# A change to a kernel

A Trainium2 kernel in Tile for eight cores. Each change is traced through the code before it is run; then its result is given, and at the end why.

## The inputs

From the reference program:

~~~python
kernel_name = 'mk_seq_preln_d1_jaxref_r8_c281ae'
~~~

The reference program's inputs, by name, type and shape, before any split over the cores:

~~~text
L0_attn_hidden_states: bfloat16 [16, 512, 128]
L0_attn_Wq: bfloat16 [128, 128]
L0_attn_bq: bfloat16 [128]
L0_attn_Wk: bfloat16 [128, 128]
L0_attn_bk: bfloat16 [128]
L0_attn_Wv: bfloat16 [128, 128]
L0_attn_bv: bfloat16 [128]
L0_attn_Wo: bfloat16 [128, 128]
L0_attn_bo: bfloat16 [128]
L0_attn_rel_bias: bfloat16 [32, 16]
L0_ffn_W1: bfloat16 [8, 128, 512]
L0_ffn_b1: bfloat16 [8, 512]
L0_ffn_W2: bfloat16 [8, 512, 128]
L0_ffn_b2: bfloat16 [8, 128]
L0_ffn_Wg: bfloat16 [128, 8]
L0_ffn_bg: bfloat16 [8]
~~~

## The kernel

This version passes the check below.

~~~python
import ml_dtypes
import numpy as np
from concourse import mybir
F32 = mybir.dt.float32
BF16 = mybir.dt.bfloat16
I32 = mybir.dt.int32
U32 = mybir.dt.uint32
ALU = mybir.AluOpType
ACT = mybir.ActivationFunctionType
P = 128
NB = 2
S = 512
D = 128
H = 16
HD = 8
E = 8
F = 512
KT = 4
G = 4
NBUCK = 32
BW = 188
WLEN = 320
BUCKET_START = [0, 1, 2, 3, 4, 5, 6, 7, 8, 9, 10, 11, 12, 13, 14, 15, 16, 18, 20, 21, 23, 25, 27, 30,
                32, 35, 39, 42, 46, 50, 54, 59]
KROWS = 15
BAND_LO, BAND_HI = 1e-11, 1e11
REC_LO, REC_HI = 1e-30, 1e17
CW = P + 8 + WLEN + 2 * KT * E
SCALE = float(1.0 / np.sqrt(HD))
EPS = 1e-5
W = "L0_attn_"
X = "L0_ffn_"
def input_shard_spec():
    return {"L0_attn_hidden_states": (("core_a", "core_b", "hbm"), None, None)}
def constants():
    ident = np.eye(P, dtype=np.float32)
    row = np.arange(P) % 32
    pos = np.arange(S)
    mk = np.zeros((P, S), np.float32)
    mq = np.zeros((P, S), np.float32)
    mk[row < 8] = 1.0
    mq[row < 8] = 1.0
    for m in range(3):
        for base in (8, 11):
            mk[row == base + m] = (pos // P == m + 1).astype(np.float32)
            mq[row == base + m] = (pos < P * (m + 1)).astype(np.float32)
    mk[row == 14] = 1.0
    cols = np.zeros((P, 8), np.float32)
    cols[:, 0] = (row >= 8) & (row < 11)
    cols[:, 1] = (row >= 11) & (row < 14)
    cols[:, 2] = row == 14
    cols[:, 3] = (row >= 8) & (row < 14)
    onehot = np.zeros((P, WLEN), np.float32)
    for xx in range(WLEN):
        rp = max(xx - 127, 0)
        bk = max(i for i in range(NBUCK) if BUCKET_START[i] <= rp)
        onehot[bk, xx] += 1.0
        onehot[NBUCK - 1, xx] -= 1.0
    iota = np.tile(np.arange(E, dtype=np.float32), (P, KT))
    half = np.tile(np.where(np.arange(E) % 2 == 0, 1.0, 0.5), (P, KT))
    return np.concatenate([ident, cols, onehot, iota, half, mk, mq], axis=1).astype(ml_dtypes.bfloat16)
def kernel(tc, ins, outs):
    nc = tc.nc
    out = outs[0]
    x_in = ins[W + "hidden_states"]
    v, sc, pe, gp = nc.vector, nc.scalar, nc.tensor, nc.gpsimd
    cnp = constants()
    ctab = nc.inline_tensor(cnp, name="consts")
    from contextlib import ExitStack
    with ExitStack() as st:
        cp = st.enter_context(tc.sbuf_pool(name="cp", bufs=1))
        wk = st.enter_context(tc.sbuf_pool(name="wk", bufs=2))
        big = st.enter_context(tc.psum_pool(name="big", bufs=3))
        small = st.enter_context(tc.psum_pool(name="small", bufs=2))
        dr = st.enter_context(tc.tile_pool(name="dr", bufs=1, space=nc_dram()))
        cs = cp.tile([P, CW], BF16, name="cs")
        masks = cp.tile([P, 2 * S], BF16, name="masks")
        x_sb = [cp.tile([P, KT, D], BF16, name=f"x{b}") for b in range(NB)]
        x_pm = [cp.tile([P, KT, D], BF16, name=f"xp{b}") for b in range(NB)]
        rb = cp.tile([NBUCK, H], BF16, name="rb")
        wqk = cp.tile([P, 2, D], BF16, name="wqk")
        bqk8 = cp.tile([8, 32], BF16, name="bqk8")
        wv = cp.tile([P, D], BF16, name="wv")
        wo = cp.tile([P, D], BF16, name="wo")
        rows = cp.tile([P, 2, D], BF16, name="rows")
        w10 = cp.tile([P, E, F], BF16, name="w10")
        wg0 = cp.tile([P, E], BF16, name="wg0")
        w1 = cp.tile([P, E, F], BF16, name="w1")
        w2 = cp.tile([P, E, KT, D], BF16, name="w2")
        wg = cp.tile([P, E], BF16, name="wg")
        b2 = cp.tile([E, D], BF16, name="b2")
        def load_x(b, hf, eng):
            eng.dma_start(out=x_sb[b][:, 2 * hf:2 * hf + 2, :],
                          in_=x_in[b].rearrange("(t p) d -> p t d", p=P)[:, 2 * hf:2 * hf + 2, :])
        load_x(0, 0, nc.sync)
        load_x(0, 1, nc.scalar)
        nc.sync.dma_start(out=cs[:], in_=ctab[:, 0:CW])
        nc.scalar.dma_start(out=rb[:], in_=ins[W + "rel_bias"][:, :])
        nc.scalar.dma_start(out=wqk[:, 0, :], in_=ins[W + "Wq"][:, :])
        nc.scalar.dma_start(out=wqk[:, 1, :], in_=ins[W + "Wk"][:, :])
        nc.sync.dma_start(out=bqk8[0:4, :], in_=ins[W + "bq"][:].rearrange("(g i) -> g i", g=G))
        nc.sync.dma_start(out=bqk8[4:8, :], in_=ins[W + "bk"][:].rearrange("(g i) -> g i", g=G))
        nc.sync.dma_start(out=masks[:], in_=ctab[:, CW:CW + 2 * S])
        ident = cs[:, 0:P]
        ccols = cs[:, P:P + 8]
        onehot = cs[0:NBUCK, P + 8:P + 8 + WLEN]
        o = P + 8 + WLEN
        iota = cs[:, o:o + KT * E].rearrange("p (t e) -> p t e", e=E)
        halfm = cs[:, o + KT * E:o + 2 * KT * E].rearrange("p (t e) -> p t e", e=E)
        mk = masks[:, 0:S]
        mq = masks[:, S:2 * S]
        sc.preload_act_table_set("exp_and_others")
        wpad = cp.tile([P, 2, G, P], BF16, name="wpad")
        gp.memset(wpad[:], 0.0)
        mhalf = cp.tile([P, KT], F32, name="mhalf")
        gp.memset(mhalf[:], -0.5)
        bpad = cp.tile([8, 4, 32], BF16, name="bpad")
        gp.memset(bpad[:], 0.0)
        va = [cp.tile([P, KT, H, 32], BF16, name=f"va{b}") for b in range(NB)]
        def vpad(b):
            gp.memset(va[b][:, :, :, HD:32], 0.0)
            gp.memset(va[b][:, :, :, HD:HD + 1], 1.0)
        rbx = cp.tile([NBUCK, G, 4, 32], BF16, name="rbx")
        gp.tensor_copy(out=rbx[:], in_=rb[:].rearrange("b (g i) -> b g i", g=G).unsqueeze(3).to_broadcast([NBUCK, G, 4, 32]))
        def pads():
            for t in range(2):
                gp.tensor_copy(out=wpad[:, t].rearrange("p g (i r) -> p g i r", r=32)[:, :, :, 0:HD],
                               in_=wqk[:, t].rearrange("p (g i j) -> p g i j", g=G, i=4))
            gp.tensor_copy(out=bpad[:, :, 0:HD], in_=bqk8[:].rearrange("a (i j) -> a i j", j=HD))
        eb = cp.tile([P, H, BW], BF16, name="eb")
        cvec = cp.tile([P, 2, G], F32, name="cvec")
        def relbias():
            wps = small.tile([H, WLEN], F32, name="sm")
            pe.matmul(wps[:], lhsT=rb[:], rhs=onehot, start=True, stop=True)
            wexp = cp.tile([H, WLEN], BF16, name="wexp")
            sc.activation(wexp[:], wps[:], ACT.Exp, scale=8.0)
            relb["wexp"] = wexp
            wdr = dr.tile([H, WLEN], BF16, name="wdr")
            nc.scalar.dma_start(out=wdr[:], in_=wexp[:])
            for q in range(4):
                (nc.sync if q % 2 else nc.scalar).dma_start(out=eb[:, 4 * q:4 * q + 4, :], in_=toep_ap(wdr, BW)[:, 4 * q:4 * q + 4, :])
        bad = cp.tile([P, 3], F32, name="bad")
        flag = [cp.tile([1, 1], I32, name=f"flag{b}") for b in range(NB)]
        ones = cp.tile([P, 1], F32, name="ones")
        def good(src, lo, hi, dst, shape):
            a = wk.tile(shape, F32, name="good")
            v.tensor_scalar(out=a[:], in0=src, scalar1=lo, scalar2=None, op0=ALU.is_ge)
            v.scalar_tensor_tensor(out=a[:], in0=src, scalar=hi, in1=a[:], op0=ALU.is_le, op1=ALU.mult)
            v.reduce_sum(out=dst, in_=a[:], axis=mybir.AxisListType.X)
            v.tensor_scalar(out=dst, in0=dst, scalar1=-1.0, scalar2=float(shape[1]), op0=ALU.mult, op1=ALU.add)
        def check_band():
            v.memset(bad[:], 0.0)
            v.memset(ones[:], 1.0)
            good(relb["wexp"][:], BAND_LO, BAND_HI, bad[0:H, 1:2], [H, WLEN])
        def check_sums(b):
            good(recs[:, b].rearrange("p t h -> p (t h)"), REC_LO, REC_HI, bad[:, 2 * b:2 * b + 1], [P, KT * H])
        def check_flag(b):
            ps = small.tile([1, 2], F32, name="sm")
            pe.matmul(ps[:], lhsT=ones[:], rhs=bad[:, b:b + 2], start=True, stop=True)
            tot = wk.tile([1, 1], F32, name="tot")
            v.reduce_sum(out=tot[:], in_=ps[:], axis=mybir.AxisListType.X)
            v.tensor_scalar(out=flag[b][:], in0=tot[:], scalar1=0.5, scalar2=None, op0=ALU.is_ge)
        relb = {}
        def columns():
            rps = small.tile([P, G, NBUCK], F32, name="sm")
            for g in range(G):
                pe.matmul(rps[:, g, :], lhsT=rbx[:, g].rearrange("b i r -> b (i r)"), rhs=ident[0:NBUCK, 0:NBUCK], start=True, stop=True)
            bps = small.tile([P, 2, G], F32, name="sm")
            pe.matmul(bps[:].rearrange("p t g -> p (t g)"), lhsT=bpad[:].rearrange("a i r -> a (i r)"), rhs=ident[0:8, 0:8], start=True, stop=True)
            ccf = cp.tile([P, 8], F32, name="ccf")
            v.tensor_copy(out=ccf[:], in_=ccols)
            cc = cp.tile([P, G], F32, name="cc")
            r31 = cp.tile([P, G], F32, name="r31")
            chi = cp.tile([P, G], BF16, name="chi")
            cl = cp.tile([P, G], F32, name="cl")
            v.tensor_scalar(out=r31[:], in0=rps[:, :, NBUCK - 1], scalar1=8.0 / SCALE, scalar2=None, op0=ALU.mult)
            v.tensor_scalar(out=cvec[:, 0, :], in0=bps[:, 0, :], scalar1=ccf[:, 3:4], scalar2=None, op0=ALU.add)
            v.scalar_tensor_tensor(out=cc[:], in0=rps[:, :, 0], scalar=8.0 / SCALE, in1=r31[:], op0=ALU.mult, op1=ALU.subtract)
            v.tensor_scalar(out=cvec[:, 1, :], in0=bps[:, 1, :], scalar1=ccf[:, 2:3], scalar2=None, op0=ALU.add)
            v.tensor_copy(out=chi[:], in_=cc[:])
            v.tensor_tensor(out=cl[:], in0=cc[:], in1=chi[:], op=ALU.subtract)
            v.scalar_tensor_tensor(out=cvec[:, 1, :], in0=chi[:], scalar=ccf[:, 0:1], in1=cvec[:, 1, :], op0=ALU.mult, op1=ALU.add)
            v.scalar_tensor_tensor(out=cvec[:, 1, :], in0=cl[:], scalar=ccf[:, 1:2], in1=cvec[:, 1, :], op0=ALU.mult, op1=ALU.add)
        def loads2():
            nc.sync.dma_start(out=wv[:], in_=ins[W + "Wv"][:, :])
            nc.sync.dma_start(out=rows[:, 0, :], in_=bc(ins[W + "bv"]))
            load_x(1, 0, nc.sync)
            load_x(1, 1, nc.sync)
        def loads3():
            nc.sync.dma_start(out=wo[:], in_=ins[W + "Wo"][:, :])
            nc.sync.dma_start(out=rows[:, 1, :], in_=bc(ins[W + "bo"]))
            nc.sync.dma_start(out=x_pm[0][:], in_=x_in[0].rearrange("(p t) d -> p t d", t=KT))
            nc.sync.dma_start(out=wg[:], in_=ins[X + "Wg"][:, :])
            nc.sync.dma_start(out=wg0[:], in_=ins[X + "Wg"][0:1, :].to_broadcast([P, E]))
            nc.sync.dma_start(out=b2[:], in_=ins[X + "b2"][:, :])
        def loadw1(q):
            es = slice(2 * q, 2 * q + 2)
            nc.sync.dma_start(out=w1[:, es, :], in_=ins[X + "W1"][es].rearrange("e d f -> d e f"))
            nc.sync.dma_start(out=w10[:, es, :], in_=ins[X + "W1"][es].rearrange("e d f -> d e f")[0:1].to_broadcast([P, 2, F]))
        def loadw2(e):
            nc.sync.dma_start(out=w2[:, e], in_=ins[X + "W2"][e].rearrange("(t p) d -> p t d", p=P))
        def loadxp1():
            nc.sync.dma_start(out=x_pm[1][:], in_=x_in[1].rearrange("(p t) d -> p t d", t=KT))
        def rstd_of(var, n, nm):
            y = wk.tile([P, n], F32, name="y" + nm)
            gp.tensor_scalar(out=y[:], in0=var, scalar1=EPS, scalar2=None, op0=ALU.add)
            gp.tensor_tensor(out=y[:], in0=y[:], in1=mhalf[:, 0:n], op=ALU.pow)
            return y
        def stats(src, nm):
            st6 = wk.tile([P, KT, 6], F32, name="st" + nm)
            mv = wk.tile([P, KT, 2], F32, name="mv" + nm)
            for t in range(KT):
                v.bn_stats(out=st6[:, t, :], in_=src[:, t, :])
            for t in range(KT):
                v.bn_aggr(out=mv[:, t, :], in_=st6[:, t, :])
            return mv, rstd_of(mv[:, :, 1], KT, nm)
        def transpose4(src, dst, add):
            tp = small.tile([P, KT, P], BF16, name="sm")
            for t in range(KT):
                pe.transpose(tp[:, t, :], src[:, t, :], ident)
            flat = tp[:].rearrange("p t q -> p (t q)")
            if add:
                v.tensor_scalar(out=dst, in0=flat, scalar1=add, scalar2=None, op0=ALU.add)
            else:
                v.tensor_copy(out=dst, in_=flat)
        xT = [cp.tile([P, S], BF16, name=f"xT{b}") for b in range(NB)]
        qa = [[cp.tile([P, S], BF16, name=f"qa{b}{g}") for g in range(G)] for b in range(NB)]
        ka = [[cp.tile([P, S], BF16, name=f"ka{b}{g}") for g in range(G)] for b in range(NB)]
        lnt = {}
        def ln1a(b):
            lnt[b] = stats(x_sb[b], "a")
        def ln1b(b):
            mv, y = lnt[b]
            xh = wk.tile([P, KT, D], BF16, name="xh")
            for t in range(KT):
                v.tensor_scalar(out=xh[:, t, :], in0=x_sb[b][:, t, :], scalar1=mv[:, t, 0:1], scalar2=y[:, t:t + 1],
                                op0=ALU.subtract, op1=ALU.mult)
            lnt[b] = xh
        def ln1c(b):
            transpose4(lnt[b], xT[b][:], None)
        def qk(b, g, t):
            ps = small.tile([P, S], F32, name="sm")
            pe.matmul(ps[:], lhsT=wpad[:, t, g, :], rhs=xT[b][:] if t == 0 else rev(xT[b], 0, KT), start=True, stop=True)
            dst, m = ((qa, mq), (ka, mk))[t]
            v.scalar_tensor_tensor(out=dst[b][g][:], in0=m, scalar=cvec[:, t, g:g + 1], in1=ps[:], op0=ALU.mult, op1=ALU.add)
        kz = [[cp.tile([P, S], BF16, name=f"kz{s}{o}") for o in range(2)] for s in range(2)]
        def kzero():
            for s in range(2):
                for o in range(2):
                    gp.memset(kz[1 - s][o][:], 0.0)
        def kspread(b, g):
            for i in range(4):
                nc.sync.dma_start(out=kz[g % 2][i % 2][32 * i:32 * i + 32, :], in_=ka[b][g][32 * i:32 * i + 32, :])
        xrev = [cp.tile([P, S], BF16, name=f"xr{b}") for b in range(NB)]
        def vrev(b):
            v.tensor_copy(out=xrev[b][:].rearrange("p (t k) -> p t k", k=P), in_=rev(xT[b], 0, KT))
        def vproj(b):
            ps = small.tile([P, KT, D], F32, name="sm")
            for t in range(KT):
                pe.matmul(ps[:, t, :], lhsT=xrev[b][:, t * P:(t + 1) * P], rhs=wv[:], start=True, stop=True)
            for t in range(KT):
                v.tensor_tensor(out=va[b][:, t, :, 0:HD], in0=ps[:, t, :].rearrange("p (h j) -> p h j", j=HD),
                                in1=rows[:, 0, :].rearrange("p (h j) -> p h j", j=HD), op=ALU.add)
        ctx = [cp.tile([P, KT, D], BF16, name=f"ctx{b}") for b in range(NB)]
        recs = cp.tile([P, NB, KT, H], F32, name="recs")
        ptiles = {}
        spsum = {}
        def score_mm(b, g, kt, pr):
            if kt == 0 and pr == 0:
                ptiles[b, g] = wk.tile([P, KT, 4, S], BF16, name="pt", bufs=3)
            ps = big.tile([P, 2, S], F32, name="bg")
            spsum[b, g, kt, pr] = ps
            for j in range(2):
                i = 2 * j + pr
                if b == 0 and g < 2:
                    pe.matmul(ps[:, j, :], lhsT=ka[b][g][32 * i:32 * i + KROWS, kt * P:(kt + 1) * P],
                              rhs=qa[b][g][32 * i:32 * i + KROWS, :], start=True, stop=True)
                else:
                    pe.matmul(ps[:, j, :], lhsT=kz[g % 2][pr][64 * j:64 * j + 64, kt * P:(kt + 1) * P],
                              rhs=qa[b][g][64 * j:64 * j + 64, :], start=True, stop=True)
        def score_exp(b, g, kt, pr):
            pt = ptiles[b, g]
            sc.activation(pt[:, kt, pr::2, :], spsum.pop((b, g, kt, pr))[:], ACT.Exp, scale=SCALE)
            if pr == 1:
                w = min(BW, S - kt * P)
                band = pt[:, kt, :, kt * P:kt * P + w]
                (v if (b, g) == (1, 3) and kt % 2 or b == 0 and kt == 3 else gp).tensor_tensor(out=band, in0=band, in1=eb[:, 4 * g:4 * g + 4, 0:w], op=ALU.mult)
        cus = {}
        def pva(b, g, hf):
            pt = ptiles[b, g]
            ps = small.tile([P, 2 * P], F32, name="sm")
            for kt in range(KT):
                for i in range(4):
                    pe.matmul(ps[32 * i:32 * i + 32, :], lhsT=va[b][:, kt, 4 * g + i, :], rhs=pt[:, kt, i, 2 * P * hf:2 * P * (hf + 1)],
                              start=(kt == 0), stop=(kt == KT - 1))
            cus[b, g, hf] = cu = wk.tile([P, 2 * P], BF16, name="cu")
            v.tensor_copy(out=cu[:], in_=ps[:])
        def pvb(b, g, hf):
            cu = cus.pop((b, g, hf))
            tp = small.tile([P, 2, 4, 32], BF16, name="sm")
            for t in range(2):
                pe.transpose(tp[:, t].rearrange("p i j -> p (i j)"), cu[:, t * P:(t + 1) * P], ident)
            rec = recs[:, b, 2 * hf:2 * hf + 2, 4 * g:4 * g + 4].unsqueeze(3)
            v.reciprocal(out=rec, in_=tp[:, :, :, HD:HD + 1])
            v.tensor_tensor(out=ctx[b][:, 2 * hf:2 * hf + 2, 32 * g:32 * g + 32].rearrange("p t (i j) -> p t i j", j=HD),
                            in0=tp[:, :, :, 0:HD], in1=rec.to_broadcast([P, 2, 4, HD]), op=ALU.mult)
        xb = [cp.tile([P, KT, D], F32, name=f"xb{b}") for b in range(NB)]
        xT2 = [cp.tile([P, S], BF16, name=f"xTT{b}") for b in range(NB)]
        comb = [cp.tile([P, KT, E], F32, name=f"comb{b}") for b in range(NB)]
        combh = [cp.tile([P, KT, E], F32, name=f"combh{b}") for b in range(NB)]
        acc = [cp.tile([P, KT, D], F32, name=f"acc{b}") for b in range(NB)]
        ob = [cp.tile([P, KT, D], BF16, name=f"ob{b}") for b in range(NB)]
        xh2 = [cp.tile([P, KT, D], BF16, name=f"xh2{b}") for b in range(NB)]
        def zero_rows():
            for b in range(NB):
                gp.memset(xh2[b][:, :, 0:1], 1.0)
        def xb_add(b):
            gp.tensor_tensor(out=xb[b][:], in0=x_pm[b][:], in1=rows[:, 1:2, :].to_broadcast([P, KT, D]), op=ALU.add)
        def w1fix(e):
            v.tensor_tensor(out=w1[:, e, :], in0=w1[:, e, :], in1=w10[:, e, :], op=ALU.subtract)
        def gatefix():
            v.tensor_tensor(out=wg[:], in0=wg[:], in1=wg0[:], op=ALU.subtract)
            nc.sync.dma_start(out=wg[0:1, :], in_=ins[X + "bg"][:].unsqueeze(0))
        def biasrow():
            nc.sync.dma_start(out=w1[0:1, :, :], in_=ins[X + "b1"][:, :].unsqueeze(0))
        def chain(b):
            T = {n: cp.tile(sh, dt, name=f"{n}{b}") for n, sh, dt in (
                ("cT", [P, S], BF16), ("lg", [P, KT, E], F32), ("mx", [P, KT, 8], F32), ("ix", [P, KT, 8], U32),
                ("df", [P, KT], F32), ("cbb", [P, KT, E], BF16), ("cbT", [E, KT, P], BF16))}
            def c0():
                transpose4(ctx[b], T["cT"][:], None)
            def c1():
                ps = small.tile([P, KT, D], F32, name="sm")
                for t in range(KT):
                    pe.matmul(ps[:, t, :], lhsT=T["cT"][:].rearrange("p (q t) -> p t q", t=KT)[:, t, :], rhs=wo[:], start=True, stop=True)
                v.tensor_tensor(out=acc[b][:], in0=ps[:], in1=xb[b][:], op=ALU.add)
            def c2():
                T["mv"], T["y"] = stats(acc[b], "b")
            def c4():
                for t in range(KT):
                    v.tensor_scalar(out=xh2[b][:, t, 1:D], in0=acc[b][:, t, 1:D], scalar1=T["mv"][:, t, 0:1], scalar2=T["y"][:, t:t + 1],
                                    op0=ALU.subtract, op1=ALU.mult)
            def c5():
                transpose4(xh2[b], xT2[b][:], None)
            def c6():
                ps = small.tile([P, KT, E], F32, name="sm")
                for t in range(KT):
                    pe.matmul(ps[:, t, :], lhsT=xT2[b][:, t * P:(t + 1) * P], rhs=wg[:], start=True, stop=True)
                lg = T["lg"]
                v.tensor_copy(out=lg[:], in_=ps[:])
                mx = T["mx"]
                ix = T["ix"]
                for t in range(KT):
                    v.max(out=mx[:, t, :], in_=lg[:, t, :])
                df = T["df"]
                v.tensor_tensor(out=df[:], in0=mx[:, :, 0], in1=mx[:, :, 1], op=ALU.subtract)
                for t in range(KT):
                    v.max_index(out=ix[:, t, :], in_max=mx[:, t, :], in_values=lg[:, t, :])
            def c7():
                th = wk.tile([P, KT], F32, name="th")
                sc.activation(th[:], T["df"][:], ACT.Tanh, scale=0.5)
                ixf = wk.tile([P, KT, 2], F32, name="ixf")
                v.tensor_copy(out=ixf[:], in_=T["ix"][:, :, 0:2])
                ww = wk.tile([P, KT, 2], F32, name="ww")
                v.tensor_scalar(out=ww[:, :, 0], in0=th[:], scalar1=0.5, scalar2=0.5, op0=ALU.mult, op1=ALU.add)
                v.tensor_scalar(out=ww[:, :, 1], in0=th[:], scalar1=-0.5, scalar2=0.5, op0=ALU.mult, op1=ALU.add)
                tmp = wk.tile([P, KT, E], F32, name="tmp")
                dsts = (comb[b], tmp)
                for k in range(2):
                    v.tensor_tensor(out=dsts[k][:], in0=iota, in1=ixf[:, :, k:k + 1].to_broadcast([P, KT, E]), op=ALU.is_equal)
                for k in range(2):
                    v.tensor_tensor(out=dsts[k][:], in0=dsts[k][:], in1=ww[:, :, k:k + 1].to_broadcast([P, KT, E]), op=ALU.mult)
                v.tensor_tensor(out=comb[b][:], in0=comb[b][:], in1=tmp[:], op=ALU.add)
                cbb = T["cbb"]
                v.tensor_copy(out=cbb[:], in_=comb[b][:])
                if b == 0:
                    v.tensor_tensor(out=combh[b][:], in0=comb[b][:], in1=halfm, op=ALU.mult)
            def c8():
                tp = small.tile([E, KT, P], BF16, name="sm")
                for t in range(KT):
                    pe.transpose(tp[:, t, :], T["cbb"][:, t, :], ident)
                cbT = T["cbT"]
                v.tensor_copy(out=cbT[:], in_=tp[:])
            def c9():
                ps2 = small.tile([P, KT, D], F32, name="sm")
                for t in range(KT):
                    pe.matmul(ps2[:, t, :], lhsT=T["cbT"][:, t, :], rhs=b2[:], start=True, stop=True)
                v.tensor_tensor(out=acc[b][:], in0=acc[b][:], in1=ps2[:], op=ALU.add)
            return [c0, c1, c2, c4, c5, c6, c7, c8, c9]
        atile = {}
        hps = {}
        def ffn_mm(b, t0, nt, e, c):
            n = min(KT, 8 // nt)
            if c == 0:
                atile[b, t0, e] = wk.tile([P, KT, nt * P], BF16, name="at", bufs=6)
            ps = big.tile([P, n, nt * P], F32, name="bg")
            hps[b, t0, e, c] = ps
            ffn_fill(ps, b, t0, nt, e, c)
        def ffn_fill(ps, b, t0, nt, e, c):
            n = min(KT, 8 // nt)
            for j in range(n):
                f = n * c + j
                pe.matmul(ps[:, j, :], lhsT=w1[:, e, f * P:(f + 1) * P], rhs=xT2[b][:, t0 * P:(t0 + nt) * P], start=True, stop=True)
        def ffn_act(b, t0, nt, e, c):
            n = min(KT, 8 // nt)
            a = atile[b, t0, e]
            ps = hps.pop((b, t0, e, c))
            dst = a[:, n * c:n * c + n, :]
            if e % 2 == 0 or b == 1:
                sc.activation(dst, ps[:], ACT.Silu if e % 2 else ACT.Gelu)
            else:
                th = wk.tile([P, n, nt * P], BF16, name="tanh")
                sc.activation(th[:], ps[:], ACT.Tanh, scale=0.5)
                v.scalar_tensor_tensor(out=dst, in0=th[:], scalar=1.0, in1=ps[:], op0=ALU.add, op1=ALU.mult)
        outps = {}
        def ffn_oa(b, t0, nt, e):
            a = atile.pop((b, t0, e))
            outps[b, t0, e] = ps = small.tile([P, nt, D], F32, name="sm")
            for t in range(nt):
                for f in range(KT):
                    pe.matmul(ps[:, t, :], lhsT=a[:, f, t * P:(t + 1) * P], rhs=w2[:, e, f, :], start=(f == 0), stop=(f == KT - 1))
        def ffn_ob(b, t0, nt, e, last):
            ps = outps.pop((b, t0, e))
            for t in range(nt):
                v.scalar_tensor_tensor(out=(ob if last else acc)[b][:, t0 + t, :], in0=ps[:, t, :], scalar=(comb if b else combh)[b][:, t0 + t, e:e + 1],
                                       in1=acc[b][:, t0 + t, :], op0=ALU.mult, op1=ALU.add)
        def ffn_out(b, t0, nt, e, last):
            ffn_oa(b, t0, nt, e)
            ffn_ob(b, t0, nt, e, last)
        exact = {}
        def exact_attention(b):
            wps = small.tile([H, WLEN], F32, name="sm")
            pe.matmul(wps[:], lhsT=rb[:], rhs=onehot, start=True, stop=True)
            wlog = wk.tile([H, WLEN], F32, name="good")
            v.tensor_scalar(out=wlog[:], in0=wps[:], scalar1=8.0, scalar2=None, op0=ALU.mult)
            if not exact:
                for n, sh, dt in (("wdl", [H, WLEN], F32), ("qd", [H, 32, S], BF16), ("kd", [H, 32, S], BF16),
                                  ("vd", [H, P, KT, 32], BF16), ("ld", [H, P, BW], F32), ("cd", [H, P, KT, HD], BF16)):
                    exact[n] = dr.tile(sh, dt, name=n)
                for n in ("mxr", "rec", "euler"):
                    exact[n] = cp.tile([P, 1], F32, name="x" + n)
            wdl, qd, kd, vd, ld, cd, mxr, rec, euler = exact.values()
            v.memset(euler[:], float(np.e))
            nc.sync.dma_start(out=wdl[:], in_=wlog[:])
            room = w10[:].rearrange("p e f -> p (e f)")
            lb4 = room[:, 0:8 * BW].bitcast(F32).rearrange("p (i w) -> p i w", i=4)
            for g in range(G):
                nc.sync.dma_start(out=lb4, in_=toep_ap(wdl, BW)[:, 4 * g:4 * g + 4, :])
                n = 4 * g
                nc.sync.dma_start(out=ld[n:n + 4].rearrange("i p w -> p i w"), in_=lb4)
                nc.sync.dma_start(out=qd[n:n + 4].rearrange("i r s -> (i r) s"), in_=qa[b][g][:])
                nc.sync.dma_start(out=kd[n:n + 4].rearrange("i r s -> (i r) s"), in_=ka[b][g][:])
            for t in range(KT):
                nc.sync.dma_start(out=vd[:, :, t, :].rearrange("h p c -> p h c"), in_=va[b][:, t])
            lb = room[:, 0:2 * BW].bitcast(F32)
            sb = room[:, 512:1536].bitcast(F32)
            pb = room[:, 1536:2048]
            pT = room[:, 2048:2560].rearrange("p (t q) -> p t q", t=KT)
            qh = room[0:32, 2560:3072]
            kh = room[0:32, 3072:3584]
            vh = room[:, 3584:3712].rearrange("p (t c) -> p t c", t=KT)
            co = room[:, 3712:3744].rearrange("p (t j) -> p t j", t=KT)
            with tc.For_i(0, H, 1) as n:
                one = bass_ds(n, 1)
                nc.sync.dma_start(out=qh, in_=qd[one].rearrange("o r s -> (o r) s"))
                nc.sync.dma_start(out=kh, in_=kd[one].rearrange("o r s -> (o r) s"))
                nc.sync.dma_start(out=vh, in_=vd[one].rearrange("o p t c -> (o p) t c"))
                nc.sync.dma_start(out=lb, in_=ld[one].rearrange("o p w -> (o p) w"))
                for qt in range(KT):
                    ps = small.tile([P, S], F32, name="sm")
                    pe.matmul(ps[:], lhsT=qh[0:KROWS, qt * P:(qt + 1) * P], rhs=kh[0:KROWS, :], start=True, stop=True)
                    v.tensor_scalar(out=sb, in0=ps[:], scalar1=SCALE, scalar2=None, op0=ALU.mult)
                    dg = sb[:, qt * P:(qt + 1) * P]
                    v.tensor_tensor(out=dg, in0=dg, in1=lb[:, 0:P], op=ALU.add)
                    if qt:
                        lw = sb[:, (qt - 1) * P:(qt - 1) * P + BW - P]
                        v.tensor_tensor(out=lw, in0=lw, in1=lb[:, P:BW], op=ALU.add)
                    v.reduce_max(out=mxr[:], in_=sb, axis=mybir.AxisListType.X)
                    v.tensor_scalar(out=sb, in0=sb, scalar1=mxr[:], scalar2=None, op0=ALU.subtract)
                    v.tensor_tensor(out=pb, in0=euler[:].to_broadcast([P, S]), in1=sb, op=ALU.pow)
                    tp = small.tile([P, KT, P], BF16, name="sm")
                    for t in range(KT):
                        pe.transpose(tp[:, t, :], pb[:, t * P:(t + 1) * P], ident)
                    v.tensor_copy(out=pT, in_=tp[:])
                    po = small.tile([P, 32], F32, name="sm")
                    for t in range(KT):
                        pe.matmul(po[:], lhsT=pT[:, t, :], rhs=vh[:, t, :], start=(t == 0), stop=(t == KT - 1))
                    v.reciprocal(out=rec[:], in_=po[:, HD:HD + 1])
                    v.tensor_scalar(out=co[:, qt, :], in0=po[:, 0:HD], scalar1=rec[:], scalar2=None, op0=ALU.mult)
                nc.sync.dma_start(out=cd[one].rearrange("o p t j -> (o p) t j"), in_=co)
            for t in range(KT):
                nc.sync.dma_start(out=ctx[b][:, t, :].rearrange("p (h j) -> p h j", j=HD),
                                  in_=cd[:, :, t, :].rearrange("h p j -> p h j"))
        every = {}
        def send(b, t0, nt, last):
            ev = cp.tile([P, 8, nt, D], BF16, name=f"every{b}{t0}")
            with tc.collective(replica_groups=[list(range(8))], shared_outs=[ev[:]], sems=1) as ccx:
                (recv,) = ccx.sems
                inc = ccx.remote_dma_broadcast_einops(ev[:].rearrange("p r t d -> p r (t d)"),
                                                      ob[b][:, t0:t0 + nt, :].rearrange("p t d -> p (t d)"),
                                                      remote_sem=recv, repeat="R p f -> S p R f")
                ccx.wait_inc(recv, inc, acquire=[ev[:]])
            dst = out[:, :, :].rearrange("(r b) (p t) d -> b p r t d", b=NB, t=KT)
            for q in range(2):
                (nc.scalar if last and q == 0 else nc.sync).dma_start(out=dst[b][:, 4 * q:4 * q + 4, t0:t0 + nt, :], in_=ev[:, 4 * q:4 * q + 4])
        ET = mybir.EngineType
        with tc.manual_schedule(engines={ET.PE, ET.Activation, ET.DVE, ET.Pool, ET.SP}):
            loads2()
            relbias()
            ln1a(0)
            pads()
            ln1b(0)
            ln1c(0)
            columns()
            qk(0, 0, 0)
            qk(0, 0, 1)
            kzero()
            ln1a(1)
            vpad(0)
            vpad(1)
            q = []
            extras = {}
            def at(k, *fns):
                extras.setdefault(k, []).extend(fns)
            def unit(b, g):
                return 32 * b + 8 * g
            for b in range(NB):
                for g in range(G):
                    for kt in range(KT):
                        for pr in range(2):
                            q.append((lambda b=b, g=g, kt=kt, pr=pr: score_mm(b, g, kt, pr),
                                      lambda b=b, g=g, kt=kt, pr=pr: score_exp(b, g, kt, pr)))
            for b in range(NB):
                for g in range(G):
                    u = unit(b, g)
                    if (b, g) != (1, 3):
                        nb, ng = (b, g + 1) if g < 3 else (b + 1, 0)
                        uq, uk = (u, u + 1) if nb == 0 else ((13, 14), (20, 21), (40, 43), (46, 48))[ng]
                        at(uq, lambda nb=nb, ng=ng: qk(nb, ng, 1))
                        if u:
                            at(max(u, uq), lambda nb=nb, ng=ng: kspread(nb, ng))
                        at(uk, lambda nb=nb, ng=ng: qk(nb, ng, 0))
                        for k, f in enumerate((pva, pvb)):
                            for hf in range(2):
                                at(u + 10 + 2 * hf + 2 * k, lambda b=b, g=g, hf=hf, f=f: f(b, g, hf))
            at(1, loads3)
            at(1, lambda: vrev(0))
            at(2, lambda: ln1b(1))
            at(3, lambda: vproj(0), zero_rows)
            at(5, lambda: ln1c(1))
            for n in range(4):
                at((10, 13, 18, 21)[n], lambda n=n: loadw1(n))
            for n, e in enumerate((1, 3, 5, 7, 0, 2, 4, 6)):
                at(26 + 2 * n, lambda e=e: loadw2(e))
                at(27 + n, lambda e=e: w1fix(e))
            at(12, check_band)
            at(16, lambda: xb_add(0))
            at(18, lambda: vrev(1))
            at(22, lambda: vproj(1), gatefix)
            at(25, loadxp1)
            at(35, biasrow)
            at(38, lambda: xb_add(1))
            ch0 = chain(0)
            def guard(b, redo):
                rv = nc.values_load(flag[b][:], min_val=0, max_val=1)
                with tc.If(rv > 0):
                    exact_attention(b)
                    for f in redo:
                        f()
            for n, f in zip((7, 9, 11, 14, 16, 17, 19, 21, 23), ch0):
                at(32 + n, f)
            at(32 + 7, lambda: check_sums(0))
            at(32 + 8, lambda: check_flag(0))
            at(32 + 10, lambda: guard(0, ch0[:2]))
            def ffn0(e, c):
                return (lambda: ffn_mm(0, 0, KT, e, c), lambda: ffn_act(0, 0, KT, e, c))
            woven = {32 + k: ((1, 3, 5, 7)[n // 2], n % 2) for n, k in enumerate((18, 19, 21, 22, 24, 25, 27, 28))}
            for n, e in enumerate((1, 3, 5)):
                at(32 + (22, 25, 29)[n], lambda e=e: ffn_out(0, 0, KT, e, False))
            at(63, lambda: pva(1, 3, 0), lambda: pva(1, 3, 1))
            full = []
            for n, it in enumerate(q):
                full.append((n, it))
                if n in woven:
                    full.append((None, ffn0(*woven[n])))
            tail_extra = {}
            def tat(k, *fns):
                tail_extra.setdefault(k, []).extend(fns)
            tail = [ffn0(e, c)[:2] for e in (0, 2, 4, 6) for c in range(2)]
            for e in (0, 2, 4, 6):
                for c in range(2):
                    tail.append((lambda e=e, c=c: ffn_mm(1, 0, KT, e, c), lambda e=e, c=c: ffn_act(1, 0, KT, e, c)))
            ch = ch1 = chain(1)
            tat(0, lambda: pvb(1, 3, 0), lambda: pvb(1, 3, 1), lambda: check_sums(1))
            tat(1, ch[0], lambda: check_flag(1))
            tat(2, ch[1], lambda: guard(1, ch1[:2]), ch[2], lambda: ffn_out(0, 0, KT, 7, False))
            tat(3, ch[3], lambda: ffn_oa(0, 0, KT, 0))
            tat(5, ch[4], lambda: ffn_ob(0, 0, KT, 0, False))
            tat(6, lambda: ffn_out(0, 0, KT, 2, False))
            tat(7, ch[5], lambda: ffn_out(0, 0, KT, 4, False))
            tat(8, lambda: ffn_out(0, 0, KT, 6, True), lambda: send(0, 0, KT, False))
            tat(11, ch[6])
            tat(12, ch[7])
            tat(13, ch[8])
            for n, e in enumerate((0, 2, 4, 6)):
                tat((14, 15, 16, 17)[n], lambda e=e: ffn_out(1, 0, KT, e, False))
            for t0, nt in ((0, 2), (2, 1), (3, 1)):
                for e in (1, 3, 5, 7):
                    post = [lambda e=e, t0=t0, nt=nt: ffn_out(1, t0, nt, e, e == 7)]
                    if e == 7:
                        post.append(lambda t0=t0, nt=nt: send(1, t0, nt, t0 == 3))
                    tail.append((lambda e=e, t0=t0, nt=nt: ffn_mm(1, t0, nt, e, 0), lambda e=e, t0=t0, nt=nt: ffn_act(1, t0, nt, e, 0), post))
            full += [(("t", n), it) for n, it in enumerate(tail)]
            LA = 2
            pend = []
            for k in range(len(full) + LA + 1):
                if k < len(full):
                    full[k][1][0]()
                if k >= LA and k - LA < len(full):
                    key, it = full[k - LA]
                    it[1]()
                    if isinstance(key, int):
                        for f in extras.get(key, ()):
                            f()
                    elif key is not None:
                        for f in tail_extra.get(key[1], ()):
                            f()
                    for f in pend:
                        f()
                    pend = it[2] if len(it) > 2 else []
            for f in pend:
                f()
def bass_ds(i, n):
    import concourse.bass as bass
    return bass.ds(i, n)
def nc_dram():
    import concourse.bass as bass
    return bass.MemoryType.DRAM
def rev(t, first, n):
    import concourse.bass as bass
    base = t[:, first * P + P - 1:first * P + P]
    ap = [list(base.ap[0])] + ([[P, n]] if n > 1 else []) + [[-1, P]]
    return bass.AP(tensor=base.tensor, offset=base.offset, ap=ap)
def bc(vec):
    return vec[:].unsqueeze(0).to_broadcast([P, vec.shape[0]])
def toep_ap(t, n):
    import concourse.bass as bass
    base = t[:, 0:n]
    return bass.AP(tensor=base.tensor, offset=base.offset, ap=[[1, P], [WLEN, H], [1, n]])
~~~

## The check

Each version is built for the chip and then run in the instruction-level simulator with its race detector on. The run must end, and the outputs must be finite and agree with the reference within bounds. A version can fail by a data race, a semaphore race, a deadlock, NaN or inf, wrong values, a read of memory that it has not written, or a refusal by the build. The simulator fills memory that was never written with NaN and refuses most reads of bytes that still belong to an earlier tile. Tile gives a tile its slot at its first write; tiles of one tag take their slots in the order in which the code first writes them, while other ready work may be reordered; a deadlock over slots is found when the kernel is built. The race detector takes semaphore waits and drains, with what follows from them, as order. Queue order serves between TensorE's matmuls and transposes, except in the row-tile case below; on another engine it does not order a compute instruction's write after an earlier compute instruction's read, whatever the distance. It also counts as data races, when nothing orders them, two engines on one PSUM bank and 32-partition quadrant, reads included; two matmuls from different row tiles of one tiling mode into one bank and quadrant; and two Pool instructions in which different Q7 cores both read or both write the same 16 partitions, the cores being counted from each operand's start partition. A wait on an engine's compute instruction covers its earlier compute instructions. Most reads of SBUF or PSUM bytes last written under another tensor's name are refused, padding included.

## Change 1, to the kernel above

~~~diff
--- before.py
+++ after.py
@@ -139,27 +139,30 @@
             nc.scalar.dma_start(out=wdr[:], in_=wexp[:])
             for q in range(4):
                 (nc.sync if q % 2 else nc.scalar).dma_start(out=eb[:, 4 * q:4 * q + 4, :], in_=toep_ap(wdr, BW)[:, 4 * q:4 * q + 4, :])
-        bad = cp.tile([P, 3], F32, name="bad")
+        ok = [cp.tile([P, KT * H + 1], F32, name=f"ok{b}") for b in range(NB)]
         flag = [cp.tile([1, 1], I32, name=f"flag{b}") for b in range(NB)]
         ones = cp.tile([P, 1], F32, name="ones")
-        def good(src, lo, hi, dst, shape):
-            a = wk.tile(shape, F32, name="good")
-            v.tensor_scalar(out=a[:], in0=src, scalar1=lo, scalar2=None, op0=ALU.is_ge)
-            v.scalar_tensor_tensor(out=a[:], in0=src, scalar=hi, in1=a[:], op0=ALU.is_le, op1=ALU.mult)
-            v.reduce_sum(out=dst, in_=a[:], axis=mybir.AxisListType.X)
-            v.tensor_scalar(out=dst, in0=dst, scalar1=-1.0, scalar2=float(shape[1]), op0=ALU.mult, op1=ALU.add)
+        def good(src, lo, hi, dst):
+            v.tensor_scalar(out=dst, in0=src, scalar1=lo, scalar2=None, op0=ALU.is_ge)
+            v.scalar_tensor_tensor(out=dst, in0=src, scalar=hi, in1=dst, op0=ALU.is_le, op1=ALU.mult)
         def check_band():
-            v.memset(bad[:], 0.0)
             v.memset(ones[:], 1.0)
-            good(relb["wexp"][:], BAND_LO, BAND_HI, bad[0:H, 1:2], [H, WLEN])
+            a = wk.tile([H, WLEN], F32, name="good")
+            good(relb["wexp"][:], BAND_LO, BAND_HI, a[:])
+            for b in range(NB):
+                v.memset(ok[b][:, KT * H:], 1.0)
+                v.tensor_reduce(out=ok[b][0:H, KT * H:], in_=a[:], op=ALU.min, axis=mybir.AxisListType.X)
         def check_sums(b):
-            good(recs[:, b].rearrange("p t h -> p (t h)"), REC_LO, REC_HI, bad[:, 2 * b:2 * b + 1], [P, KT * H])
+            good(recs[:, b].rearrange("p t h -> p (t h)"), REC_LO, REC_HI, ok[b][:, 0:KT * H])
         def check_flag(b):
-            ps = small.tile([1, 2], F32, name="sm")
-            pe.matmul(ps[:], lhsT=ones[:], rhs=bad[:, b:b + 2], start=True, stop=True)
+            ps = small.tile([1, KT * H + 1], F32, name="sm")
+            pe.matmul(ps[:], lhsT=ones[:], rhs=ok[b][:], start=True, stop=True)
             tot = wk.tile([1, 1], F32, name="tot")
             v.reduce_sum(out=tot[:], in_=ps[:], axis=mybir.AxisListType.X)
-            v.tensor_scalar(out=flag[b][:], in0=tot[:], scalar1=0.5, scalar2=None, op0=ALU.is_ge)
+            v.tensor_scalar(out=flag[b][:], in0=tot[:], scalar1=float(P * (KT * H + 1)) - 0.5, scalar2=None, op0=ALU.is_lt)
+        flagreg = {}
+        def load_flag(b):
+            flagreg[b] = nc.values_load(flag[b][:], min_val=0, max_val=1)
         relb = {}
         def columns():
             rps = small.tile([P, G, NBUCK], F32, name="sm")
@@ -201,19 +204,17 @@
             nc.sync.dma_start(out=w2[:, e], in_=ins[X + "W2"][e].rearrange("(t p) d -> p t d", p=P))
         def loadxp1():
             nc.sync.dma_start(out=x_pm[1][:], in_=x_in[1].rearrange("(p t) d -> p t d", t=KT))
-        def rstd_of(var, n, nm):
-            y = wk.tile([P, n], F32, name="y" + nm)
+        def rstd_of(var, n, y):
             gp.tensor_scalar(out=y[:], in0=var, scalar1=EPS, scalar2=None, op0=ALU.add)
             gp.tensor_tensor(out=y[:], in0=y[:], in1=mhalf[:, 0:n], op=ALU.pow)
             return y
-        def stats(src, nm):
+        def stats(src, nm, mv, y):
             st6 = wk.tile([P, KT, 6], F32, name="st" + nm)
-            mv = wk.tile([P, KT, 2], F32, name="mv" + nm)
             for t in range(KT):
                 v.bn_stats(out=st6[:, t, :], in_=src[:, t, :])
             for t in range(KT):
                 v.bn_aggr(out=mv[:, t, :], in_=st6[:, t, :])
-            return mv, rstd_of(mv[:, :, 1], KT, nm)
+            return mv, rstd_of(mv[:, :, 1], KT, y)
         def transpose4(src, dst, add):
             tp = small.tile([P, KT, P], BF16, name="sm")
             for t in range(KT):
@@ -228,7 +229,7 @@
         ka = [[cp.tile([P, S], BF16, name=f"ka{b}{g}") for g in range(G)] for b in range(NB)]
         lnt = {}
         def ln1a(b):
-            lnt[b] = stats(x_sb[b], "a")
+            lnt[b] = stats(x_sb[b], "a", wk.tile([P, KT, 2], F32, name="mva"), wk.tile([P, KT], F32, name="ya"))
         def ln1b(b):
             mv, y = lnt[b]
             xh = wk.tile([P, KT, D], BF16, name="xh")
@@ -326,7 +327,7 @@
         def chain(b):
             T = {n: cp.tile(sh, dt, name=f"{n}{b}") for n, sh, dt in (
                 ("cT", [P, S], BF16), ("lg", [P, KT, E], F32), ("mx", [P, KT, 8], F32), ("ix", [P, KT, 8], U32),
-                ("df", [P, KT], F32), ("cbb", [P, KT, E], BF16), ("cbT", [E, KT, P], BF16))}
+                ("df", [P, KT], F32), ("mv", [P, KT, 2], F32), ("y", [P, KT], F32), ("cbb", [P, KT, E], BF16), ("cbT", [E, KT, P], BF16))}
             def c0():
                 transpose4(ctx[b], T["cT"][:], None)
             def c1():
@@ -335,7 +336,7 @@
                     pe.matmul(ps[:, t, :], lhsT=T["cT"][:].rearrange("p (q t) -> p t q", t=KT)[:, t, :], rhs=wo[:], start=True, stop=True)
                 v.tensor_tensor(out=acc[b][:], in0=ps[:], in1=xb[b][:], op=ALU.add)
             def c2():
-                T["mv"], T["y"] = stats(acc[b], "b")
+                stats(acc[b], "b", T["mv"], T["y"])
             def c4():
                 for t in range(KT):
                     v.tensor_scalar(out=xh2[b][:, t, 1:D], in0=acc[b][:, t, 1:D], scalar1=T["mv"][:, t, 0:1], scalar2=T["y"][:, t:t + 1],
@@ -477,7 +478,7 @@
                         v.tensor_tensor(out=lw, in0=lw, in1=lb[:, P:BW], op=ALU.add)
                     v.reduce_max(out=mxr[:], in_=sb, axis=mybir.AxisListType.X)
                     v.tensor_scalar(out=sb, in0=sb, scalar1=mxr[:], scalar2=None, op0=ALU.subtract)
-                    v.tensor_tensor(out=pb, in0=euler[:].to_broadcast([P, S]), in1=sb, op=ALU.pow)
+                    gp.tensor_tensor(out=pb, in0=euler[:].to_broadcast([P, S]), in1=sb, op=ALU.pow)
                     tp = small.tile([P, KT, P], BF16, name="sm")
                     for t in range(KT):
                         pe.transpose(tp[:, t, :], pb[:, t * P:(t + 1) * P], ident)
@@ -562,16 +563,16 @@
             at(38, lambda: xb_add(1))
             ch0 = chain(0)
             def guard(b, redo):
-                rv = nc.values_load(flag[b][:], min_val=0, max_val=1)
-                with tc.If(rv > 0):
+                with tc.If(flagreg[b] > 0):
                     exact_attention(b)
                     for f in redo:
                         f()
-            for n, f in zip((7, 9, 11, 14, 16, 17, 19, 21, 23), ch0):
+            for n, f in zip((7, 8, 9, 13, 16, 17, 19, 21, 23), ch0):
                 at(32 + n, f)
-            at(32 + 7, lambda: check_sums(0))
-            at(32 + 8, lambda: check_flag(0))
-            at(32 + 10, lambda: guard(0, ch0[:2]))
+            at(32 + 6, lambda: check_sums(0))
+            at(32 + 7, lambda: check_flag(0))
+            at(32 + 8, lambda: load_flag(0))
+            extras[32 + 9].insert(0, lambda: guard(0, ch0[:2]))
             def ffn0(e, c):
                 return (lambda: ffn_mm(0, 0, KT, e, c), lambda: ffn_act(0, 0, KT, e, c))
             woven = {32 + k: ((1, 3, 5, 7)[n // 2], n % 2) for n, k in enumerate((18, 19, 21, 22, 24, 25, 27, 28))}
@@ -593,8 +594,8 @@
             ch = ch1 = chain(1)
             tat(0, lambda: pvb(1, 3, 0), lambda: pvb(1, 3, 1), lambda: check_sums(1))
             tat(1, ch[0], lambda: check_flag(1))
-            tat(2, ch[1], lambda: guard(1, ch1[:2]), ch[2], lambda: ffn_out(0, 0, KT, 7, False))
-            tat(3, ch[3], lambda: ffn_oa(0, 0, KT, 0))
+            tat(2, ch[1], ch[2], lambda: load_flag(1), lambda: ffn_out(0, 0, KT, 7, False))
+            tat(3, lambda: guard(1, ch1[:3]), ch[3], lambda: ffn_oa(0, 0, KT, 0))
             tat(5, ch[4], lambda: ffn_ob(0, 0, KT, 0, False))
             tat(6, lambda: ffn_out(0, 0, KT, 2, False))
             tat(7, ch[5], lambda: ffn_out(0, 0, KT, 4, False))
~~~

### Trace

1. The hunks, in order.
- `bad` [P,3] becomes `ok[b]` [P,65] F32, two tiles. `good` writes its 0/1 mask straight into `dst`. `check_band` reduces with `ALU.min` into column 64, `check_sums` fills columns 0:64, and `check_flag` multiplies all 65 columns into an `sm` tile. The threshold becomes `is_lt` 8319.5.
- `load_flag` splits `values_load` from the `If`, through `flagreg`.
- `stats`/`rstd_of` take `mv` and `y` from the caller. `ln1a` passes tiles `mva`, `ya`; `chain` passes fixed tiles `mv{b}`, `y{b}`.
- The `pow` in `exact_attention` moves from `v` to `gp`.
- Chain 0 slots become 39, 40, 41, 45, ...; `check_sums` at 38, `check_flag` at 39, `load_flag` at 40, guard at the front of 41.
- Tail: c2 runs before guard(1), and the redo becomes `ch1[:3]`.

2. Are all 65 columns of `ok[b]` written before the matmul reads them? `check_band` runs at 12 and, for both b, does `v.memset(ok[b][:, KT * H:], 1.0)` on 128 partitions. `tensor_reduce` then overwrites partitions 0..15 of column 64. `check_sums(0)` at 38 writes 0:64 on all partitions, and `check_flag(0)` at 39 reads. For b=1 these are tail 0 and tail 1. `ones` is also set at 12. Every byte has a writer under the name `ok{b}`.

3. Are the `recs` complete at 38, one slot earlier than before? For (0,3), u=24: `pva` at 34 and 36, `pvb` at 24+10+0+2=36 and 24+10+2+2=38. The last `pvb` and `check_sums(0)` therefore share key 38. The `pvb` lambda was appended in the b/g loop, while `at(32 + 6, ...)` comes after it, so `extras[38]` runs `pvb(0,3,1)` first. For b=1, `tat(0, ...)` lists both `pvb` calls before `check_sums(1)`. The complete set is read.

4. Arithmetic of the flag. With all values in range, each of 128x65 entries is 1, so `ps` holds 65 values of 128 and `tot` is 8320. `float(P * (KT * H + 1)) - 0.5` is 8319.5, so `is_lt` gives 0. One bad entry gives 8319 and flag 1. A band failure zeroes one partition's column-64 entry through the min, again 8319 or less. A NaN sum compares false and counts as bad. These integers are exact in fp32. The sense matches `flagreg[b] > 0`.

5. Operand legality in the checks. `good` on the band takes `wexp` BF16 [16,320] and writes F32 `a`. The reduce is [16,320] along X into [16,1], both starting at partition 0. The 65-column output is 260 bytes in one bank, with `start=True, stop=True`, and is read by `reduce_sum` inside the same function. The two-input `scalar_tensor_tensor` starts both inputs at partition 0. Nothing here violates an engine rule.

6. Does c0 at 39 see all of `ctx[0]`? `pvb(0,3,1)` at 38 is the last writer. c1 at 40 needs `xb[0]` (added at 16) and `wo` (loaded at 1). `extras[41].insert(0, ...)` needs key 41 to exist; the zip put c2 there (32+9). Thus c0, c1, load, guard, c2 run in that order, and c2 reads `acc[0]` after the possible redo. This order is right.

7. Can the guard deadlock on slots held open across it? At key 41 the `sm` users all finish within their own functions: `pva(1,0,0)` only comes at 42, so no `cu` is open either. The `bg` tiles in flight are not needed by the If body. In tail 3 the guard precedes `ffn_oa(0)`, whose `sm` tile stays open until `ffn_ob` at tail 5. Placing guard after it would have left one `sm` slot; here both are free. No cycle appears.

8. The `good` tag now has three allocations: `check_band`, and `wlog` in each guard. With two buffers the third takes the first slot, whose last reader is the DVE reduce at 12. `stb` also has three in chain code: c2(0), c2(1), the redo c2(1); the third needs c2(0) finished, long before. No wait is unsatisfiable.

9. Register life. `values_load` runs at 40 and is used at 41; for b=1 at tail 2 and tail 3. No loop or If lies between either pair, and the two live under different dictionary keys. Each engine's load waits for DVE's write of `flag`, which waits for an earlier PE matmul; DVE does not wait for anything after the load. That is acyclic.

10. The newest dependency: c2(1) now writes `T["y"]` on Pool before the If, the If rewrites it, and c4 on DVE reads it afterwards. On the skipped path, does c4 still wait for the first Pool write? `T["mv"]` and `T["y"]` are fixed `cp` tiles, so both writes and the read carry the same name, and the first write lies outside the If. An `If` is scheduled as a unit and dependencies across it are tracked by access history. A similar cross-engine pattern was already present: `sm` slots read by DVE before the guard, reused inside by PE, then reused outside. That similarity alone does not prove the join; what supports it is that semaphores are generated from those accesses. The rotating `mvb`/`yb` tiles would have left c4 pointing at a tile written only inside the If, and the fixed names remove that.

11. `gp.tensor_tensor(out=pb, in0=euler..., in1=sb, op=ALU.pow)`: all operands are SBUF (`room` is `w10`, `euler` is `cp`). The Trainium skill states that GpSimd cannot touch PSUM, and none is touched. `pow` on Pool is already used by `rstd_of`, on F32. The output is bf16, partitions 0..127 for every operand, so each core stays on its own 16. `pb` is then read by PE, a tracked dependency. With flag 0 the body does not execute in the run anyway, but must build.

12. `st6`, `mva`, `ya` for `ln1a(0)` and `ln1a(1)`: two buffers each, `lnt[b]` holds the tiles until `ln1b`. Two allocations fit. New `cp` names `ok0`, `mv0`, `y0` and their b=1 twins collide with no printed name.

13. Space: growth is about 0.5 KiB per partition. The printed tiles come to roughly 200,000 bytes against about 208 KiB, more than 5 KiB clear.

14. Weighing. No fault was found in data coverage, order, arithmetic or slots. The riskiest new access is c4(1)'s DVE read of `y1` after a skipped If, closed by the fixed tile `("y", [P, KT], F32)` first written outside the block. The remaining risk is the builder's handling of Pool work inside the If and its loop. The forecast is that the version will pass.

Verdict before the run: it passes the check (chance of passing: 85 in 100).

### Result

The version passed the check.

## Why change 1 passed

A near version read memory that it had not written, or went out of bounds:

~~~text
concourse.bass_interp.WorkerFailure: Worker process crashed during simulation: 1 (exit code 1), 2 (exit code 1), 3 (exit code 1), 4 (exit code 1), 5 (exit code 1), 6 (exit code 1), 7 (exit code 1), 8 (exit code 1)
Worker 1 raised RuntimeError: Attempt to read data for sbuf tensor mvb_1723 (id: 163) accessed memory that's potentially conflicting with
- mvb_1008 (line 214, id: 126)
(The other workers' errors are in this exception's `raised`, and on stderr.)
~~~

From that version to this one (the hunks that bear on the fault; 2 others are left out):

~~~diff
--- before.py
+++ after.py
@@ -205,17 +205,15 @@
         def loadxp1():
             nc.sync.dma_start(out=x_pm[1][:], in_=x_in[1].rearrange("(p t) d -> p t d", t=KT))
-        def rstd_of(var, n, nm):
-            y = wk.tile([P, n], F32, name="y" + nm)
+        def rstd_of(var, n, y):
             gp.tensor_scalar(out=y[:], in0=var, scalar1=EPS, scalar2=None, op0=ALU.add)
             gp.tensor_tensor(out=y[:], in0=y[:], in1=mhalf[:, 0:n], op=ALU.pow)
             return y
-        def stats(src, nm):
+        def stats(src, nm, mv, y):
             st6 = wk.tile([P, KT, 6], F32, name="st" + nm)
-            mv = wk.tile([P, KT, 2], F32, name="mv" + nm)
             for t in range(KT):
                 v.bn_stats(out=st6[:, t, :], in_=src[:, t, :])
             for t in range(KT):
                 v.bn_aggr(out=mv[:, t, :], in_=st6[:, t, :])
-            return mv, rstd_of(mv[:, :, 1], KT, nm)
+            return mv, rstd_of(mv[:, :, 1], KT, y)
         def transpose4(src, dst, add):
             tp = small.tile([P, KT, P], BF16, name="sm")
@@ -330,5 +328,5 @@
             T = {n: cp.tile(sh, dt, name=f"{n}{b}") for n, sh, dt in (
                 ("cT", [P, S], BF16), ("lg", [P, KT, E], F32), ("mx", [P, KT, 8], F32), ("ix", [P, KT, 8], U32),
-                ("df", [P, KT], F32), ("cbb", [P, KT, E], BF16), ("cbT", [E, KT, P], BF16))}
+                ("df", [P, KT], F32), ("mv", [P, KT, 2], F32), ("y", [P, KT], F32), ("cbb", [P, KT, E], BF16), ("cbT", [E, KT, P], BF16))}
             def c0():
                 transpose4(ctx[b], T["cT"][:], None)
@@ -339,5 +337,5 @@
                 v.tensor_tensor(out=acc[b][:], in0=ps[:], in1=xb[b][:], op=ALU.add)
             def c2():
-                T["mv"], T["y"] = stats(acc[b], "b")
+                stats(acc[b], "b", T["mv"], T["y"])
             def c4():
                 for t in range(KT):
~~~

The weak place is the tail. `tat(3, lambda: guard(1, ch1[:3]), ch[3], ...)` puts c2 into the redo, so c2's code is emitted twice for b=1: once at tail 2, always executed, and once inside `tc.If(flagreg[b] > 0)`. c4 follows the If and must read valid mean and rstd whether or not the body ran.

The line that keeps this right is the `chain` dictionary with `("mv", [P, KT, 2], F32), ("y", [P, KT], F32)`: fixed `cp` tiles, filled by `stats(acc[b], "b", T["mv"], T["y"])`. Both emissions write the same tile, so a skipped body leaves tail 2's values in place.

In the near version, `T["mv"], T["y"] = stats(acc[b], "b")` took new `wk` tiles on each call. Emitting the redo rebound `T["mv"]`, so c4 was built to read a tile whose only writer sat in the If. With the flag 0 nothing wrote it, and its bytes still belonged to an earlier tile: `mvb_1723` against `mvb_1008`. The first is the redo's tile; the second is likely c2(0)'s, since the redo's is the third allocation over two buffers and here reuses the first slot. The deciding rule, that most reads of bytes still owned by another tile are refused, comes from the check and the message. The move of `pow` to `gp` plays no part.

On a chip. No chip run of this version is shown, and a pass in the simulator leaves that open.

The trace in hindsight. The forecast was right. Step 10 decided it: it named the rotating tiles, the read by c4 after a skipped If, and the fixed names that remove the fault, which is what the near version's message shows. Recounted: 128 x 65 = 8320 with threshold 8319.5; `pva` at 34 and 36, `pvb` at 36 and 38; two `ok` tiles of 260 bytes replace 12 bytes; the printed tiles come to about 200,400 bytes of about 212,800. Step 10's tracking across the If and step 14's doubt about Pool work inside it rested on inference about the builder; the pass settles that both build and that the path run, likely the skipped one, meets the check. The taken path was likely not run.

To carry over. When code that allocates a pool tile is emitted again inside a conditional, check which tile the reads after the block are bound to; it must have been written on the skipped path too, as a fixed tile written before the block is.
